# A change to a kernel

A Trainium2 kernel in raw Bass. Each change is traced through the code before it is run; then its result is given, and at the end why.

## The inputs

From the reference program:

~~~python
kernel_name = 'mk_prb_d4_jaxref_r8_775e81'
~~~

The reference program's inputs, by name, type and shape:

~~~text
L0_attn_inputs: float32 [16, 256, 128]
L0_attn_W_in: float32 [128, 512]
L0_attn_K_conv: float32 [4, 1, 256]
L0_attn_b_conv: float32 [256]
L0_attn_W_x: float32 [128, 96]
L0_attn_W_dt: float32 [64, 256]
L0_attn_b_dt: float32 [256]
L0_attn_A_log: float32 [256, 16]
L0_attn_D: float32 [256]
L0_attn_W_out: float32 [256, 128]
L0_attn_b_out: float32 [128]
L0_ffn_norm_weight: float32 [128]
L0_ffn_router_weight: float32 [16, 128]
L0_ffn_router_bias: float32 [16]
L0_ffn_fc1_weight: float32 [12, 512, 128]
L0_ffn_fc1_bias: float32 [12, 512]
L0_ffn_fc2_weight: float32 [12, 128, 512]
L0_ffn_fc2_bias: float32 [12, 128]
L0_ffn_constant_vectors: float32 [2, 128]
L1_attn_Wq: float32 [128, 128]
L1_attn_bq: float32 [128]
L1_attn_Wk: float32 [128, 128]
L1_attn_bk: float32 [128]
L1_attn_Wv: float32 [128, 128]
L1_attn_bv: float32 [128]
L1_attn_Wo: float32 [128, 128]
L1_attn_bo: float32 [128]
L1_ffn_w1: float32 [8, 352, 128]
L1_ffn_w2: float32 [8, 128, 352]
L1_ffn_w3: float32 [8, 352, 128]
L1_ffn_new_w1: float32 [1, 352, 128]
L1_ffn_new_w2: float32 [1, 128, 352]
L1_ffn_new_w3: float32 [1, 352, 128]
L1_ffn_gate_weight: float32 [8, 128]
L1_ffn_new_gate_weight: float32 [1, 128]
L1_ffn_gate_bias: float32 [1]
L2_attn_w_qkv: float32 [128, 384]
L2_attn_b_qkv: float32 [384]
L2_attn_a_q: float32 [8, 16]
L2_attn_b_q: float32 [16, 8]
L2_attn_a_v: float32 [8, 16]
L2_attn_b_v: float32 [16, 8]
L2_attn_w_proj: float32 [128, 128]
L2_attn_b_proj: float32 [128]
L2_ffn_ln_g: float32 [128]
L2_ffn_ln_b: float32 [128]
L2_ffn_attn_w: float32 [128, 128]
L2_ffn_attn_b: float32 [128]
L2_ffn_gate_w: float32 [128, 8]
L2_ffn_w1: float32 [8, 128, 512]
L2_ffn_b1: float32 [8, 512]
L2_ffn_w2: float32 [8, 512, 128]
L2_ffn_b2: float32 [8, 128]
L2_ffn_next_w: float32 [128, 128]
L2_ffn_next_b: float32 [128]
L3_attn_ln_g: float32 [128]
L3_attn_ln_b: float32 [128]
L3_attn_W_in: float32 [128, 640]
L3_attn_b_in: float32 [640]
L3_attn_W_out: float32 [256, 128]
L3_attn_b_out: float32 [128]
L3_attn_gamma_q: float32 [128]
L3_attn_beta_q: float32 [128]
L3_attn_gamma_k: float32 [128]
L3_attn_beta_k: float32 [128]
L3_ffn_wg: float32 [128, 8]
L3_ffn_w1: float32 [8, 128, 512]
L3_ffn_b1: float32 [8, 512]
L3_ffn_w2: float32 [8, 512, 128]
L3_ffn_b2: float32 [8, 128]
~~~

## The kernel

This version passes the check below. Parts that the changes do not touch are left out, as marked.

~~~python
from collections import namedtuple
from contextlib import ExitStack, contextmanager
import concourse.bass as bass
from concourse import mybir
F32 = mybir.dt.float32
BF16 = mybir.dt.bfloat16
I32 = mybir.dt.int32
ALU = mybir.AluOpType
ACT = mybir.ActivationFunctionType
AX_X = mybir.AxisListType.X
P = 128
D = 128
# ... lines 13 to 23 left out
DI, DS, DTR, TAPS = 256, 16, 64, 4
DC = DI // P
# ... lines 26 to 300 left out
def mamba_front(nc, g, t, u, gate_d, delta, bc_d, r, disp, ybuf, scattered, f):
# ... lines 302 to 308 left out
    with section(nc, "front", *ROUTE, "xz_ready", "gate_ready", "gate_out0", "gate_out1", "act_done", "biased",
                 "b_out_in", "near_in", "delta_in", "dt_ready", "dtx_done", "z_ready", "zb_done", "bc_done",
                 "bc_out0", "bc_out1", "abs_done", "exp_done", "ln_done", "delta_done", "neg_a") as s:
        gate = s.sb("gate", [P, 2, DC, T])
# ... lines 313 to 316 left out
        b_dt = s.sb("b_dt", [P, DC])
# ... lines 318 to 323 left out
        e = s.sb("e", [P, DC, N])
# ... lines 325 to 335 left out
        with nc.Block() as block:
# ... lines 337 to 373 left out
            def _(pe):
# ... lines 375 to 386 left out
                def steps(ch):
# ... lines 388 to 392 left out
                    for c in range(DC):
# ... lines 394 to 396 left out
                for b in range(BATCH):
# ... lines 398 to 406 left out
                    for c in range(DC):
# ... lines 408 to 412 left out
                    for c in range(DC):
# ... lines 414 to 424 left out
            def _(act):
# ... lines 426 to 437 left out
                for b in range(BATCH):
# ... lines 439 to 447 left out
                    for c in range(DC):
                        ins = nc.scalar.activation(u[:, c, b * T:(b + 1) * T], g.ps[:, 2 * p, c * T:(c + 1) * T],
                                                   ACT.Silu, bias=f.bc[:, c:c + 1])
                    ins.then_inc(s.act_done, 1)
                nc.scalar.preload_act_table_set("natural_log_exp_and_others")
                exponent(0)
                exponent(1)
                logarithm(0)
                absolute(BESIDE)
                exponent(2)
                logarithm(1)
                absolute(BESIDE + 1)
                for ch in range(3, NCH):
                    exponent(ch)
                    logarithm(ch - 1)
                    if ch == BESIDE:
                        absolute(BESIDE + 2)
                act.wait_ge(f.scan_in, 48)
                nc.scalar.activation(f.a_neg[:], f.a_neg[:], ACT.Exp).then_inc(s.neg_a, 1)
                logarithm(NCH - 1)
            @block.vector
            def _(dve):
                def take(ch):
                    dve.wait_ge(s.dt_ready, ch + 1)
                    if ch >= 2:
                        dve.wait_ge(s.z_ready, ch - 1)
                        dve.wait_ge(bc_out[ch % 2], ch // 2 * 16)
                    nc.vector.tensor_copy(dtx[:, ch % 2], g.ps[:, dt_bank(ch), :]).then_inc(s.dtx_done, 1)
                    nc.vector.tensor_copy(bc[:, ch % 2], g.ps[0:W, bc_bank(ch), :]).then_inc(s.bc_done, 1)
                def give(ch):
                    dve.wait_ge(s.z_ready, ch + 1)
                    for c in range(DC):
                        ins = nc.vector.tensor_scalar(delta[:, c, cols(ch)], g.ps[:, z_bank(ch) + c, :], b_dt[:, c:c + 1],
                                                      None, ALU.add)
                    ins.then_inc(s.zb_done, 1)
                def finish(ch):
                    dve.wait_ge(s.ln_done, ch + 1)
                    d = delta[:, :, cols(ch)]
                    nc.vector.scalar_tensor_tensor(out=d, in0=d, scalar=0.0, in1=e[:, :, cols(ch)],
                                                   op0=ALU.max, op1=ALU.add).then_inc(s.delta_done, 1)
                job.vector(dve)
                dve.wait_ge(s.b_out_in, 16)
                nc.vector.tensor_tensor(g.x[:], g.x[:], b_out[:, None, :].to_broadcast([P, NT, D]),
                                        ALU.add).then_inc(s.biased, 1)
                dve.wait_ge(s.delta_in, 64)
                take(0)
                for ch in range(1, BESIDE):
                    give(ch - 1)
                    take(ch)
                give(BESIDE - 1)
                take(BESIDE)
                take(BESIDE + 1)
                give(BESIDE)
                give(BESIDE + 1)
                take(BESIDE + 2)
                finish(0)
                finish(1)
                give(BESIDE + 2)
                for ch in range(2, NCH - 1):
                    finish(ch)
                dve.wait_ge(s.neg_a, 1)
                nc.vector.tensor_scalar(f.a_neg[:], f.a_neg[:], -1.0, None, ALU.mult).then_inc(s.neg_a, 1)
                finish(NCH - 1)
def mamba_scan(nc, g, t, u, gate_d, delta, bc_d, disp, ybuf, r, scattered, f):
    TT = 2 * T
    NB = N // TT
    NQ = NB * DS
    NU = NQ * DC
    DA, E0_BANK, BO, E1_BANK = 0, 4, 5, 7
    Y_BANK = (3, 6)
    PIECES = TT // P
    RING, HELD = 3, 4
    NE, CT = E0 - FIRST_MLP0, CAP0 // P
    W2, B1, B2, WN = FC * P, 2 * FC * P, 2 * FC * P + FC, 2 * FC * P + FC + D
    FIRST, SPACING = NT - SCATTERED_IN_FRONT + 3, 6
    TURN, UP0, UP1, DOWN0, DOWN1 = 0, 2, 4, 6, 7
    A_TURN, A_UP0, A_UP1 = 2, 4, 6
    GRP, SLOTS = 4, 4
    NGRP = NT // GRP
    Q_GATHER = FIRST + SPACING * (NE - 1) + 11
# ... lines 528 to 534 stand in the diff
        d_diag = s.sb("d_diag", [P, DC, P])
        exp_centre = s.sb("exp_centre", [P, 1])
        du = s.sb("du", [P, 2, DC, TT])
        b_rows = s.sb("b_rows", [P, HELD, TT])
        c_rows = s.sb("c_rows", [P, HELD, TT])
        hc = s.sb("hc", [P, RING, TT])
        yg = s.sb("yg", [P, DC, TT])
        gate = s.sb("gate", [P, DC, TT])
        ew = s.sb("ew", [P, 2, WN])
        exin = s.sb("exin", [P, 2, CT, D])
        ext = s.sb("ext", [P, CAP0])
        eht = s.sb("eht", [P, FC, CAP0])
        eyo = s.sb("eyo", [P, CT, D])
        free = g.xn_t[:].rearrange("p (k t) -> p k t", t=TT)
        bu, h = free[:, 0:HELD], free[:, HELD:HELD + 3]
        gb = g.xn[:].rearrange("p (j k i) d -> p j k i d", j=SLOTS, k=2)
        gathered = s.sems[:NGRP]
        weighted, weighted_bank = (s.weighted0, s.weighted1), (E0_BANK, E1_BANK)
        ew_in, ex_in = (s.ew_in0, s.ew_in1), (s.ex_in0, s.ex_in1)
        b_in, c_in = (s.b_in0, s.b_in1, s.b_in2, s.b_in3), (s.c_in0, s.c_in1, s.c_in2, s.c_in3)
        def span(b):
# ... lines 556 to 561 stand in the diff
        def due(q):
            if q < Q_GATHER:
                return 0
            return min(2 * NT, -(-(q - Q_GATHER + 1) * 2 * NT // (Q_LAST - 4 - Q_GATHER)))
        def combined_at(q):
            return range(due(q - 3) // (2 * GRP), due(q - 2) // (2 * GRP)) if 0 <= q < NQ else range(0)
        last_groups = range(due(NQ - 3) // (2 * GRP), NGRP)
        with nc.Block() as block:
            @block.sync
            def _(sp):
                def load_gate(b):
                    if b >= 1:
                        sp.wait_ge(s.yg_ready, b * DC)
                    sp.dma_start(gate[:], gate_d[:, :, span(b)]).then_inc(s.gate_in, 16)
                def load_b(q):
                    if q >= NQ:
                        return
                    b, n = divmod(q, DS)
                    if q >= HELD:
                        sp.wait_ge(s.bu_made, (q - HELD + 1) * DC)
                    sp.dma_start(b_rows[:, q % HELD], bc_d[:, n, span(b)].to_broadcast([P, TT])).then_inc(b_in[q % HELD], 16)
                def load_c(q):
                    if q >= NQ:
# ... lines 585 to 591 stand in the diff
                    if e >= 2:
                        sp.wait_ge(s.y_ready, e - 1)
                    sp.dma_start(ew[:, e % 2], t["f0_packed"][e]).then_inc(ew_in[e % 2], 16)
                def load_tokens(e):
                    if e >= 2:
                        sp.wait_ge(s.turned, e - 1)
                    sp.dma_start(exin[:, e % 2], disp[e * CAP0:(e + 1) * CAP0, :].rearrange("(t p) d -> p t d", p=P)
                                 ).then_inc(ex_in[e % 2], 16)
                def store_result(e):
                    sp.wait_ge(s.y_out, e + 1)
                    sp.dma_start(ybuf[e * CAP0:(e + 1) * CAP0, :].rearrange("(t p) d -> p t d", p=P),
                                 eyo[:]).then_inc(s.stored, 16)
                for q in range(HELD):
                    load_b(q)
                    load_c(q)
                load_gate(0)
                load_weights(0)
                load_weights(1)
                for q in range(NQ):
                    b, n = divmod(q, DS)
                    load_b(q + HELD)
                    load_c(q + HELD)
                    if q == FIRST - 2:
                        sp.wait_ge(scattered, 2 * NT * 16)
                        load_tokens(0)
                        load_tokens(1)
                    e = phase(q, TURN + 1)
                    if e is not None and e + 2 < NE:
                        load_tokens(e + 2)
                    e = phase(q, DOWN1 + 2)
                    if e is not None:
                        store_result(e)
                        if e + 2 < NE:
                            load_weights(e + 2)
                    if b >= 1 and n == 2:
                        load_gate(b)
            @block.gpsimd
            def _(pool):
                nc.gpsimd.memset(exp_centre[:], EXP_CENTRE).then_inc(s.zeroed, 1)
# ... lines 631 to 636 stand in the diff
                    if n == 0:
                        pool.wait_ge(s.stored, NE * 16)
                    if n % (2 * GRP) == 0 and j >= SLOTS:
                        for choice in range(2):
                            pool.wait_ge(weighted[choice], j - SLOTS + 1)
                    pool.indirect_dma_start(gb[:, j % SLOTS, k, i % GRP, :], None, ybuf,
                                            bass.IndirectOffsetOnAxis(ap=r.rows_i[:, k, i:i + 1], axis=0),
                                            bounds_check=ybuf.shape[0] - 1, oob_is_err=False).then_inc(gathered[j], 16)
                for c in range(DC):
                    inputs(0, c)
                for q in range(NQ):
                    b, n = divmod(q, DS)
                    if n == 0:
                        pool.wait_ge(s.du_ready, (b + 1) * DC)
                    pool.wait_ge(b_in[q % HELD], (q // HELD + 1) * 16)
                    for c in range(DC):
                        i = q * DC + c
                        if i >= HELD:
# ... lines 655 to 660 stand in the diff
                        i = SCATTERED_IN_FRONT + q
                        scatter(nc, pool, scattered, g.xn, disp, r, 2, range(i, i + 1))
                    for n in range(due(q - 1), due(q)):
                        fetch(n)
            @block.tensor
            def _(pe):
                def skip_term(b, c):
                    if b >= 1:
                        pe.wait_ge(s.yg_ready, (b - 1) * DC + c + 1)
                    if b == 0 and c == 0:
                        pe.wait_ge(s.skip_made, DC)
# ... lines 672 to 678 stand in the diff
                    if k == 0:
                        pe.wait_ge(s.yg_ready, (b + 1) * DC)
                        if b >= 1:
                            pe.wait_ge(s.o_taken, b)
                        if b == NB - 1:
                            pe.wait_ge(s.combined, 2 * NGRP)
                    out = g.ps[:, BO, k * D:(k + 1) * D]
                    for c in range(DC):
                        nc.tensor.matmul(out, yg[:, c, k * P:(k + 1) * P], w_out[:, c, :], start=(c == 0), stop=False)
                    nc.tensor.matmul(out, g.ident[:], g.x[:, b * PIECES + k, :], start=False,
                                     stop=True).then_inc(s.o_ready, 1)
                def expert(q, part):
                    for half, offset in ((0, DOWN0), (1, DOWN1)):
                        e = phase(q, offset)
                        if e is None:
                            continue
                        pe.wait_ge(s.act_done, (e + 1) * FC)
                        i = 2 * half + part
                        out = g.ps[:, E1_BANK, i * D:(i + 1) * D]
                        for f in range(FC):
                            ins = nc.tensor.matmul(out, eht[:, f, i * P:(i + 1) * P],
                                                   ew[:, e % 2, W2 + f * P:W2 + (f + 1) * P], start=(f == 0),
                                                   stop=(f == FC - 1))
                        if i == CT - 1:
                            ins.then_inc(s.y_ready, 1)
                    for half, offset in ((0, UP0), (1, UP1)):
                        e = phase(q, offset)
                        if e is None:
                            continue
                        if half == 0 and part == 0:
                            pe.wait_ge(ew_in[e % 2], (e // 2 + 1) * 16)
                            pe.wait_ge(s.xt_ready, e + 1)
                        if half == 0 and part == 1 and e >= 1:
                            pe.wait_ge(s.y_out, e)
                        if half == 1:
                            pe.wait_ge(s.act_done, e * FC + part + 1)
                        f = 2 * half + part
                        nc.tensor.matmul(g.ps[:, (E0_BANK, E1_BANK)[part], :], ew[:, e % 2, f * P:(f + 1) * P], ext[:],
                                         start=True, stop=True).then_inc(s.h_ready, 1)
                    e = phase(q, TURN)
                    if e is not None and part == 1:
                        pe.wait_ge(ex_in[e % 2], (e // 2 + 1) * 16)
                        if e >= 1:
                            pe.wait_ge(s.act_done, e * FC)
                        for i in range(CT):
                            ins = nc.tensor.transpose(g.ps[:, E0_BANK, i * P:(i + 1) * P], exin[:, e % 2, i, :],
                                                      g.ident[:])
                        ins.then_inc(s.turned, 1)
                for q in range(NQ):
                    b, n = divmod(q, DS)
                    if n == 1:
                        skip_term(b, 1)
                    if q >= 1:
                        sum_states(2 * q - 1)
                    expert(q, 0)
                    if n == 0:
                        skip_term(b, 0)
                    sum_states(2 * q)
                    if b >= 1 and 2 <= n < 2 + PIECES:
                        project(b - 1, n - 2)
                    expert(q, 1)
                sum_states(NU - 1)
                for k in range(PIECES):
                    project(NB - 1, k)
            @block.scalar
            def _(act):
                act.wait_ge(s.zeroed, 2)
                def decay(i):
                    q, c = divmod(i, DC)
                    b, n = divmod(q, DS)
                    if i >= RING:
                        act.wait_ge(s.scan_done, i - RING + 1)
                    nc.scalar.activation(inner(g.ps[:, DA + i % RING, :]), inner(delta[:, c, span(b)]), ACT.Exp,
                                         scale=a_neg[:, c, n:n + 1], bias=exp_centre[:]).then_inc(s.da_ready, 1)
                def take_out(b):
                    act.wait_ge(s.o_ready, (b + 1) * PIECES)
                    nc.scalar.copy(rows(g.x[:, b * PIECES:(b + 1) * PIECES, :]), g.ps[:, BO, :]).then_inc(s.o_taken, 1)
                def expert(q):
                    e = phase(q, A_TURN)
                    if e is not None:
                        act.wait_ge(s.turned, e + 1)
                        if e >= 1:
                            act.wait_ge(s.h_ready, e * FC)
                        nc.scalar.copy(ext[:], g.ps[:, E0_BANK, :]).then_inc(s.xt_ready, 1)
                    for half, offset in ((0, A_UP0), (1, A_UP1)):
                        e = phase(q, offset)
                        if e is None:
                            continue
                        for f, at in ((2 * half, E0_BANK), (2 * half + 1, E1_BANK)):
                            act.wait_ge(s.h_ready, e * FC + f + 1)
                            if e >= 1 and f == 0:
                                act.wait_ge(s.y_ready, e)
                            nc.scalar.activation(eht[:, f, :], g.ps[:, at, :], ACT.Gelu,
                                                 bias=ew[:, e % 2, B1 + f:B1 + f + 1]).then_inc(s.act_done, 1)
                def weigh(j, k):
                    act.wait_ge(gathered[j], 2 * GRP * 16)
                    if j == 0:
                        act.wait_ge(s.y_out, NE)
                    else:
                        act.wait_ge(s.combined, 2 * (j - 1) + k + 1)
                    for i in range(GRP):
                        ins = nc.scalar.activation(g.ps[:, weighted_bank[k], i * D:(i + 1) * D],
                                                   gb[:, j % SLOTS, k, i, :], ACT.Copy,
                                                   scale=r.w[:, k, j * GRP + i:j * GRP + i + 1])
                    ins.then_inc(weighted[k], 1)
                def skip_scale(c):
                    nc.scalar.activation(d_diag[:, c, :], g.ident[:], ACT.Copy,
                                         scale=d_col[:, c:c + 1]).then_inc(s.skip_made, 1)
                for q in range(NQ):
                    b, n = divmod(q, DS)
                    decay(2 * q)
                    if q == 0:
                        for c in range(DC):
                            skip_scale(c)
                    for j in combined_at(q - 1):
                        weigh(j, 1)
                    decay(2 * q + 1)
                    if b >= 1 and n == 2 + PIECES:
                        take_out(b - 1)
                    expert(q)
                    for j in combined_at(q):
                        weigh(j, 0)
                for j in combined_at(NQ - 1):
                    weigh(j, 1)
                for j in last_groups:
                    for k in range(2):
                        weigh(j, k)
                take_out(NB - 1)
            @block.vector
            def _(dve):
                v = nc.vector
                v.memset(g.ps[:, DA:DA + RING, :].rearrange("p k (n t) -> p (k n) t", t=T)[:, :, 0:1], 0.0
                         ).then_inc(s.zeroed, 1)
                def unit(i):
# ... lines 813 to 822 stand in the diff
                    v.tensor_tensor(hc[:, i % RING], h[:, i % 3], c_rows[:, q % HELD], ALU.mult).then_inc(s.hc_ready, 1)
                def gated(b, c):
                    dve.wait_ge(s.sum_done, ((b + 1) * DS - 1) * DC + c + 1)
                    if c == 0:
                        dve.wait_ge(s.gate_in, (b + 1) * 16)
                        if b >= 1:
                            dve.wait_ge(s.o_ready, b * PIECES)
                    v.tensor_tensor(yg[:, c], g.ps[:, Y_BANK[c], :], gate[:, c], ALU.mult).then_inc(s.yg_ready, 1)
                def take_result(e):
                    dve.wait_ge(s.y_ready, e + 1)
                    if e >= 1:
                        dve.wait_ge(s.stored, e * 16)
                    v.tensor_tensor(eyo[:], g.ps[:, E1_BANK, :].rearrange("p (t d) -> p t d", d=D),
                                    ew[:, e % 2, None, B2:B2 + D].to_broadcast([P, CT, D]), ALU.add).then_inc(s.y_out, 1)
                def combine(j, k):
                    dve.wait_ge(weighted[k], j + 1)
                    n = 2 * j + k
                    if n:
                        dve.wait_ge(s.combined, n)
                    dve.wait_ge(s.o_taken, min((j + 1) * GRP // PIECES, NB - 1))
                    xs = rows(g.x[:, j * GRP:(j + 1) * GRP, :])
                    v.tensor_tensor(xs, g.ps[:, weighted_bank[k], :], xs, ALU.add).then_inc(s.combined, 1)
                for q in range(NQ):
                    b, n = divmod(q, DS)
                    unit(2 * q)
                    if b >= 1 and n == 0:
                        gated(b - 1, 0)
                    e = phase(q, DOWN1 + 1)
                    if e is not None:
                        take_result(e)
                    for j in combined_at(q - 1):
                        combine(j, 0)
                    unit(2 * q + 1)
                    if b >= 1 and n == 0:
                        gated(b - 1, 1)
                    for j in combined_at(q - 1):
                        combine(j, 1)
                for j in combined_at(NQ - 1):
                    for k in range(2):
                        combine(j, k)
                for j in last_groups:
                    for k in range(2):
                        combine(j, k)
                for c in range(DC):
                    gated(NB - 1, c)
SCATTERED_IN_FRONT = 28
def scatter(nc, pool, done, src, disp, r, top, tiles=range(NT)):
    for i in tiles:
        for k in range(top):
            pool.indirect_dma_start(disp, bass.IndirectOffsetOnAxis(ap=r.scat_i[:, k, i:i + 1], axis=0),
                                    src[:, i, :], None, bounds_check=disp.shape[0] - 1,
                                    oob_is_err=False).then_inc(done, 16)
ROUTE = ("r_in", "r_iota", "r_step", "r_shift", "r_exp", "r_chosen", "r_pos", "r_placed", "r_done")
def routing(nc, g, s, sb, t, title, n_exp, top, cap, first, r, banks=(1, 2), scale=None):
    E, K = n_exp, top
    LB, (POS, TOT) = 7, banks
    biased = title in ("route0", "route1")
    bias = r.bias if title == "route0" else sb("bias", [P, E])
    rev = sb("rev", [P, E])
    lg = sb("lg", [P, NT, E])
    p = sb("p", [P, NT, E])
    tmp = sb("tmp", [P, NT, E])
    oh = sb("onehot", [P, K, NT, E])
    chosen = sb("chosen", [P, NT, E], BF16)
    mx = sb("mx", [P, NT])
    val = sb("val", [P, K, NT])
    rm = sb("rm", [P, K, NT])
    sm = sb("sm", [P, NT])
    tot = sb("tot", [P, E, NT])
    inc = sb("inc", [P, E, NT])
    cont = sb("cont", [P, E, NT])
    pos = sb("pos", [P, NT, E])
    slot = sb("slot", [P, K, NT])
    keep = sb("keep", [P, K, NT])
    scat = sb("scat", [P, K, NT])
    cnt = sb("cnt", [P, E])
    cnt_i = sb("cnt_i", [P, E], I32)
    n_tiles = sb("n_tiles", [P, E])
    ends = sb("ends", [P, E])
    ones_e = sb("ones_e", [P, E])
# ... lines 903 to 1257 left out
def gated_and_experts(nc, g, t, out, disp, ybuf, r):
# ... lines 1259 to 1265 left out
    HELD = 3
# ... lines 1267 to 1271 left out
    with section(nc, "gau", *ROUTE, *names, "w_in", "xs_ready", "turned", "xt_ready",
                 "z_ready", "u_ready", "v_ready", "z_done", "u_done", "v_done", "vb_done", "scaled", "qk_ready",
                 "s_ready", "relu_done", "a_ready", "o_ready", "g_ready", "f_ready", "f_taken", "x_step", "biased", "marked", "cleared", "scattered",
# ... lines 1275 to 1311 left out
        exin = s.sb("exin", [P, HELD, CT, ROW])
# ... lines 1313 to 1325 left out
        with nc.Block() as block:
            @block.sync
            def _(sp):
# ... lines 1329 to 1331 left out
                def load_tokens(e):
                    if e >= HELD:
                        for p in range(2):
                            sp.wait_ge(stored[p], landed(p, e - HELD + 1))
                    sp.dma_start(exin[:, e % HELD], disp[e * CAP3:(e + 1) * CAP3, :].rearrange("(t p) d -> p t d", p=P)
                                 ).then_inc(ex_in[e % HELD], 16)
                sp.wait_ge(s.scattered, NT * 16)
                for e in range(HELD):
                    load_tokens(e)
                for e in range(E3):
                    if e + 2 < E3:
                        load_weights(e + 2)
                    if e + HELD < E3:
                        load_tokens(e + HELD)
# ... lines 1346 to 1359 left out
            def _(pool):
# ... lines 1361 to 1372 left out
                for c in range(NC):
                    lo, n = CUTS[c % 2]
                    pool.wait_ge(s.y_out, c + 1)
                    for i in range(n):
                        place = exin[:, c // 2 % HELD, lo + i, ID:ID + 1].bitcast(I32)
# ... lines 1378 to 1380 left out
            def _(pe):
# ... lines 1382 to 1425 left out
                def values(b):
# ... lines 1427 to 1435 left out
                    ins.then_inc(s.o_ready, 1)
# ... lines 1437 to 1443 left out
                def turn_tokens(c):
# ... lines 1445 to 1448 left out
                    pe.wait_ge(ex_in[e % HELD], (e // HELD + 1) * 16)
# ... lines 1450 to 1453 left out
                    for i in range(n):
                        ins = nc.tensor.transpose(g.ps[:, TY_BANK, i * P:(i + 1) * P], exin[:, e % HELD, lo + i, 0:D],
# ... lines 1456 to 1509 left out
            def _(act):
# ... lines 1511 to 1542 left out
                def silu_v(b):
# ... lines 1544 to 1546 left out
                    if b >= 2:
                        act.wait_ge(s.o_ready, b - 1)
# ... lines 1549 to 1585 left out
            def _(dve):
# ... lines 1587 to 1590 left out
                def attend(b):
# ... lines 1592 to 1594 left out
                    if b >= 1:
                        dve.wait_ge(s.o_ready, b)
# ... lines 1597 to 1618 left out
                def gated(b):
                    dve.wait_ge(s.o_ready, b + 1)
# ... lines 1621 to 1770 left out
def attention(nc, g, title, prologue, project, wv, bv, wo, bo, q_parts, k_parts, causal, scale, moe=None, disp=None,
# ... lines 1772 to 1776 left out
    RING = 4
# ... lines 1778 to 1797 left out
    with section(nc, title, *names, *PROJECT, "w_in", "filled", "ones_set", "consts", "biased", "qk_in0", "qk_in1", "qk_in2", "qk_in3",
                 "mx_in0", "mx_in1", "m_ready", "m_taken", "m_step", "nm_ready", "turned_nm", "mt_ready",
                 "s_ready", "p_ready", "pv_done", "o_taken", "ot_turned", "r_step", "n_done", "back_turned",
# ... lines 1801 to 1867 left out
        pr = s.sb("pr", [P, RING, 2, W])
# ... lines 1869 to 1888 left out
        def last_sums():
            return range(sum(len(due_sums(step)) for step in steps), 2 * NT) if moe else []
# ... lines 1891 to 1900 left out
        with nc.Block() as block:
# ... lines 1902 to 1954 left out
            def _(pe):
# ... lines 1956 to 2007 left out
                def values(gi, k):
                    b, jg = divmod(gi, NG)
                    if k == 0:
                        if jg == 0:
                            pe.wait_ge(s.vx_ready, b + 1)
                        if gi >= 1:
                            pe.wait_ge(s.o_taken, gi)
                        pe.wait_ge(s.p_ready, 2 * gi + 2)
                    q0 = k * P if causal else 0
                    for r in range(4):
                        i, half = 2 * gi + r // 2, r % 2
                        ins = nc.tensor.matmul(g.ps[r * 32:(r + 1) * 32, O_BANK, q0:T],
                                               vx[:, b % 2, k, 4 * jg + r, :],
                                               pr[:, i % RING, half, k * T:k * T + T - q0],
# ... lines 2022 to 2024 left out
                def turn_outputs(b, q):
                    pe.wait_ge(s.o_taken, (b + 1) * NG)
# ... lines 2027 to 2066 left out
                for step in steps:
                    b, j = divmod(step, PAIRS)
                    if (moe or dense) and step == MID:
                        pe.wait_ge(s.m_taken, MID + LEAD)
                        pe.wait_ge(s.p_ready, MID)
                        pe.wait_ge(s.o_taken, MID // 2 - 1)
# ... lines 2073 to 2091 left out
            def _(act):
# ... lines 2093 to 2096 left out
                def exponent(i):
                    act.wait_ge(s.s_ready, i + 1)
                    if i >= RING:
                        act.wait_ge(s.pv_done, i // 2 - 1)
                    at = 2 * s_slot(i)
                    nc.scalar.activation(pr[:, i % RING], g.ps[:, at:at + 2, 0:W], ACT.Exp,
                                         scale=scale).then_inc(s.p_ready, 1)
                def take_outputs(gi):
                    act.wait_ge(s.pv_done, gi + 1)
                    nc.scalar.copy(ot[:, gi // NG % 2, gi % NG, :], g.ps[:, O_BANK, 0:T]).then_inc(s.o_taken, 1)
# ... lines 2107 to 2462 left out
def layer0(nc, g, t, x_in):
    with ExitStack() as l:
# ... lines 2465 to 2467 left out
        gate_d = nc.dram_tensor("gate0", (P, DC, N), F32, kind="Internal").ap()
        bc_d = nc.dram_tensor("states0", (1, 2 * DS, N), F32, kind="Internal").ap()
        m = l.enter_context(section(nc, "moe0", "scattered", "taps_in", "taps_scaled", "scan_in", "bias_in"))
        u = l.enter_context(nc.sbuf_tensor("u", [P, DC, N], F32))
        delta = l.enter_context(nc.sbuf_tensor("delta", [P, DC, N], F32))
# ... lines 2473 to 2482 left out
        f.a_neg = l.enter_context(nc.sbuf_tensor("a_neg", [P, DC, DS], F32))
        f.d_col = l.enter_context(nc.sbuf_tensor("d_col", [P, DC], F32))
        f.w_out = l.enter_context(nc.sbuf_tensor("w_out_m", [P, DC, D], F32))
        with ExitStack() as c:
            f.bc = c.enter_context(nc.sbuf_tensor("b_conv", [P, DC], F32))
# ... lines 2488 to 2517 left out
        g.before = sb("before", [P, P], BF16)
# ... lines 2519 to 2531 left out
def layouts(i):
# ... lines 2533 to 2546 left out
    o["m_a_log"] = c(np.asarray(i["L0_attn_A_log"]).reshape(DC, P, DS).transpose(1, 0, 2))
    o["m_d"] = cols(i["L0_attn_D"])
    o["m_w_out"] = c(np.asarray(i["L0_attn_W_out"]).reshape(DC, P, D).transpose(1, 0, 2))
# ... lines 2550 to 2621 left out
~~~

## The check

Each version is built for the chip and then run in the instruction-level simulator with its race detector on. The run must end, and the outputs must be finite and agree with the reference within bounds. A version can fail by a data race, a semaphore race, a deadlock, NaN or inf, wrong values, a read of memory that it has not written, or a refusal by the build. The simulator fills memory that was never written with NaN and refuses most reads of bytes that still belong to an earlier tile.

## Change 1, to the kernel above

~~~diff
--- before.py
+++ after.py
@@ -528,7 +528,7 @@
     Q_LAST = NQ - 3
     names = [f"gathered{j}" for j in range(NGRP)]
     with section(nc, "scan", *names, "skip_made", "zeroed", "du_ready", "bu_made",
-                 "da_ready", "scan_done", "hc_ready", "sum_done", "yg_ready", "o_ready", "o_taken",
+                 "da_ready", "scan_done", "hc_ready", "hc_pool", "sum_done", "yg_ready", "o_ready", "o_taken",
                  "gate_in", "b_in0", "b_in1", "b_in2", "b_in3", "c_in0", "c_in1", "c_in2", "c_in3", "ew_in0", "ew_in1", "ex_in0", "ex_in1", "turned", "xt_ready", "h_ready",
                  "act_done", "y_ready", "y_out", "stored", "weighted0", "weighted1", "combined") as s:
         a_neg, d_col, w_out = f.a_neg, f.d_col, f.w_out
@@ -556,6 +556,12 @@
             return slice(b * TT, (b + 1) * TT)
         def inner(ap):
             return ap.rearrange("p (k t) -> p k t", t=T)[:, :, 1:T]
+        def by_pool(i):
+            return i % 8 == 7
+        def read_by_pool(i):
+            return sum(by_pool(k) for k in range(i))
+        def read_by_vector(i):
+            return i - read_by_pool(i)
         def phase(q, offset):
             e, rest = divmod(q - FIRST - offset, SPACING)
             return e if rest == 0 and 0 <= e < NE else None
@@ -585,7 +591,9 @@
                         return
                     b, n = divmod(q, DS)
                     if q >= HELD:
-                        sp.wait_ge(s.hc_ready, (q - HELD + 1) * DC)
+                        sp.wait_ge(s.hc_ready, read_by_vector((q - HELD + 1) * DC))
+                        if read_by_pool((q - HELD + 1) * DC):
+                            sp.wait_ge(s.hc_pool, read_by_pool((q - HELD + 1) * DC))
                     sp.dma_start(c_rows[:, q % HELD], bc_d[:, DS + n, span(b)].to_broadcast([P, TT])
                                  ).then_inc(c_in[q % HELD], 16)
                 def load_weights(e):
@@ -631,6 +639,14 @@
                 def inputs(b, c):
                     nc.gpsimd.tensor_tensor(du[:, b % 2, c], delta[:, c, span(b)], u[:, c, span(b)],
                                             ALU.mult).then_inc(s.du_ready, 1)
+                def read_out(i):
+                    q = i // DC
+                    pool.wait_ge(s.scan_done, i + 1)
+                    pool.wait_ge(c_in[q % HELD], (q // HELD + 1) * 16)
+                    if i >= RING:
+                        pool.wait_ge(s.sum_done, i - RING + 1)
+                    nc.gpsimd.tensor_tensor(hc[:, i % RING], h[:, i % 3], c_rows[:, q % HELD],
+                                            ALU.mult).then_inc(s.hc_pool, 1)
                 def fetch(n):
                     i, k = divmod(n, 2)
                     j = i // GRP
@@ -655,6 +671,8 @@
                             pool.wait_ge(s.scan_done, i - HELD + 1)
                         nc.gpsimd.tensor_tensor(bu[:, i % HELD], b_rows[:, q % HELD], du[:, b % 2, c],
                                                 ALU.mult).then_inc(s.bu_made, 1)
+                        if i >= 2 and by_pool(i - 2):
+                            read_out(i - 2)
                     if n in (5, 9) and b + 1 < NB:
                         inputs(b + 1, (n - 5) // 4)
                     if q < NT - SCATTERED_IN_FRONT:
@@ -672,7 +690,10 @@
                     nc.tensor.matmul(g.ps[:, Y_BANK[c], :], d_diag[:, c, :], u[:, c, span(b)], start=True, stop=False)
                 def sum_states(i):
                     q, c = divmod(i, DC)
-                    pe.wait_ge(s.hc_ready, i + 1)
+                    if by_pool(i):
+                        pe.wait_ge(s.hc_pool, read_by_pool(i + 1))
+                    else:
+                        pe.wait_ge(s.hc_ready, read_by_vector(i + 1))
                     nc.tensor.matmul(g.ps[:, Y_BANK[c], :], g.ident[:], hc[:, i % RING], start=False,
                                      stop=(q % DS == DS - 1)).then_inc(s.sum_done, 1)
                 def project(b, k):
@@ -813,10 +834,14 @@
                     q, c = divmod(i, DC)
                     dve.wait_ge(s.da_ready, i + 1)
                     dve.wait_ge(s.bu_made, i + 1)
+                    if i >= 3 and by_pool(i - 3):
+                        dve.wait_ge(s.hc_pool, read_by_pool(i - 2))
                     v.tensor_tensor_scan(h[:, i % 3], g.ps[:, DA + i % RING, :], bu[:, i % HELD], 0.0,
                                          ALU.mult, ALU.add).then_inc(s.scan_done, 1)
+                    if by_pool(i):
+                        return
                     dve.wait_ge(s.scan_done, i + 1)
-                    if c == 0:
+                    if c == 0 or by_pool(i - 1):
                         dve.wait_ge(c_in[q % HELD], (q // HELD + 1) * 16)
                     if i >= RING:
                         dve.wait_ge(s.sum_done, i - RING + 1)
~~~

### Trace

1. The hunks, in order.
 - Names: a semaphore `hc_pool` is added to the "scan" section.
 - Helpers: `by_pool(i)` is true for i % 8 == 7. `read_by_pool(i)` counts such units below i, and `read_by_vector(i)` counts the rest.
 - `load_c` on SP: the wait on `hc_ready` becomes two waits, on `hc_ready` and `hc_pool`. It touches `c_rows[:, q % 4]`.
 - `read_out(i)` on GpSimd: reads `h[:, i % 3]` and `c_rows[:, q % 4]`, writes `hc[:, i % 3]`, increments `hc_pool`.
 - GpSimd loop: after the `bu` product of unit i, `read_out(i - 2)` is called if that unit belongs to GpSimd.
 - `sum_states` on PE: waits on one of the two semaphores.
 - `unit` on VectorE: a wait on `hc_pool` before the scan, an early return for GpSimd units, and a changed condition for the `c_in` wait.

2. Which units move? DC = 256 // 128 = 2 and DS = 16, so i = 2q + c. The condition i % 8 == 7 means c = 1 and q % 4 == 3: units 7, 15, 23, 31 and so on. NQ = NB * 16 and NU = NB * 32, so NU is a multiple of 8 whatever NB is. The last unit, NU - 1, is 7 modulo 8 and is a moved unit.

3. Is the operand legal on GpSimd? `h` and `bu` are both slices of `free`, a view of `g.xn_t`. GpSimd already writes `bu` there, `hc` and `c_rows` come from `s.sb`, and the scan's PSUM operand stays on VectorE. The Trainium skill's page on PSUM says GpSimd cannot touch PSUM at all; `read_out` names no `g.ps`. This closes.

4. Does `load_c` free its slot correctly? Load q = 4 reuses slot 0, last read by units 0 and 1. The wait is `read_by_vector(2)` = 2 on `hc_ready`, and `read_by_pool(2)` = 0 skips the second wait. Load q = 7 reuses slot 3, read by units 6 and 7. `read_by_vector(8)` = 7 and `read_by_pool(8)` = 1, so both readers have finished. For the last load, q = NQ - 1, the bound is 2(NQ - 4) = NU - 8, and `read_by_pool` gives NU/8 - 1. That value matters again in steps 9 and 11.

5. First trip of `read_out`, unit 7. GpSimd makes `bu` 9 after `pool.wait_ge(s.scan_done, 6)`, then calls `read_out(7)`. It waits for `scan_done` 8, `c_in[3]` at 16 and `sum_done` at 5.
 - The `h` slot is 1, written by scan 7; `scan_done` 8 covers it, since VectorE is the only incrementer and works in order.
 - The `hc` slot is 1, last read by PE for unit 4; `sum_done` 5 covers that read.
 - `c_rows` slot 3 cannot be reloaded until `hc_pool` reaches 1, by step 4.
 Could the wait for scan 7 form a cycle? Scan 7 needs `bu_made` 8, already issued on GpSimd, and `da_ready` 8, where decay 7 needs `scan_done` 5. `sum_done` 5 needs only units 0 to 4. No cycle appears here.

6. Does VectorE overwrite `h` too early? Scan 10 writes `h` slot 1. At i = 10, `by_pool(7)` holds, and the line `dve.wait_ge(s.hc_pool, read_by_pool(i - 2))` waits for `read_by_pool(8)` = 1, which is the completion of `read_out(7)`. GpSimd issues `read_out(7)` before `bu` 10, and unit 10 needs `bu` 10 anyway, so the new wait asks for nothing later in GpSimd's order. VectorE's write of `hc` slot 1 at unit 10 waits `sum_done` 8, which follows PE's read of unit 7. Both closed.

7. Does the early return lose a `c_in` wait? Only c = 1 units return, and unit 8 has c = 0, so `if c == 0 or by_pool(i - 1)` still waits there. Unit 6 waited for row 3 itself. On PE, `sum_states(7)` waits `hc_pool` 1, and `sum_states(8)` waits `read_by_vector(9)` = 8, the eighth VectorE product (units 0 to 6, then 8). The counts match.

8. Last trip: who performs `read_out(NU - 1)`? The call sits inside GpSimd's loop over q and c, under `if i >= 2 and by_pool(i - 2):`. The largest i is NU - 1, so the largest candidate is i - 2 = NU - 3, which is 5 modulo 8. The last call is therefore made at i = NU - 7, for unit NU - 9. Unit NU - 1 would need i = NU + 1. After the c loop the printed GpSimd code holds only `inputs`, the scatter and `fetch(n)` inside the q loop, and then `@block.tensor` follows; no call drains the tail.

9. Does VectorE do that product instead? `unit(NU - 1)` issues the scan and then meets `if by_pool(i): return`, which is true. The product is issued by neither engine. The total of `hc_pool` increments is NU/8 - 1.

10. Who waits for it? PE's tail runs `sum_states(NU - 1)`, which takes the first branch: `pe.wait_ge(s.hc_pool, read_by_pool(i + 1))` asks for `read_by_pool(NU)` = NU/8. With NB = 1 for illustration, four increments are asked for (units 7, 15, 23, 31) and three are made. The value never arrives, and `sum_done` stops at NU - 1. VectorE's `gated(NB - 1, 1)` waits for `sum_done` at (NB * 16 - 1) * 2 + 2 = NU and stops too. PE's `project(NB - 1, 0)` never runs, and ScalarE's `take_out(NB - 1)` waits for `o_ready` for ever.

11. Could something fail earlier? SP's greatest wait on `hc_pool` is NU/8 - 1, which is met. VectorE's last wait is at i = NU - 6, for unit NU - 9, also met. Each `hc_pool` wait has one ordered incrementer, so no semaphore race is seen. GpSimd's `fetch` waits lie before `bu` products that VectorE already needed, and the `read_out` of a unit comes one q later than its `bu`; no earlier cycle was found.

12. Weighing: slot reuse and counts hold in the steady state. The missing last `read_out` is certain on every schedule, since NU is a multiple of 8. The forecast is that PE hangs on `hc_pool` at the final `sum_states`, with VectorE and ScalarE waiting behind it.

Verdict before the run: it deadlocks (chance of passing: 2 in 100).

### Result

The version deadlocked.

~~~text
DeadlockException: Deadlock detected!
simulate(): machine quiescent with 11 timeline(s) still parked — deadlock:
  Core 0: PE is stuck at I-4128 (Matmult, kernel.py:697): scan_hc_pool (Sem124) is 31 and must be >= 32. Everything found on this core that adds to it has run; PL I-3053 (TensorTensor, kernel.py:648) is the last in program order.
  Core 0: SP is stuck at I-6668 (EventSemaphore, just after kernel.py:597): barrier_Pool_Activation_PE_DVE_SP_release (Sem97) is 0 and must be >= 1. PL I-6671 (EventSemaphore, just before kernel.py:54) would add 4, but comes 1 instruction after I-6670, where PL is stuck; 17 more instructions would add to it.
  Core 0: DVE is stuck at I-6655 (TensorTensor, kernel.py:855): scan_sum_done (Sem125) is 255 and must be >= 256. PE I-4128 (Matmult, kernel.py:697) would add 1, but PE is stuck at it.
  Core 0: PL is stuck at I-6670 (EventSemaphore, just before kernel.py:54): barrier_Pool_Activation_PE_DVE_SP_gather (Sem96) is 1 and must be >= 4. ACT I-6661 (Drain, just after kernel.py:776) would add 1, but comes 2 instructions after I-4911, where ACT is stuck; 70 more instructions would add to it.
  Core 0: ACT is stuck at I-4911 (TensorCopy, kernel.py:776): scan_o_ready (Sem127) is 28 and must be >= 32. PE I-4134 (Matmult, kernel.py:709) w
~~~

## Trying a fix

Step 8 found it: `scan_hc_pool` at 31, with 32 wanted by PE's last `sum_states`, is NU/8 - 1 against NU/8 for NU = 256. The `i - 2` call omits `read_out(255)`; GpSimd must issue it after its q loop, since `unit(255)` returns early.

~~~diff
--- before.py
+++ after.py
@@ -681,4 +681,5 @@
                     for n in range(due(q - 1), due(q)):
                         fetch(n)
+                read_out(NU - 1)
             @block.tensor
             def _(pe):
~~~

The tail call waits for `scan_done` 256, `c_in[3]` at 512 and `sum_done` 253, none of which needs unit 255's product, and supplies the 32nd increment. PE then reaches `sum_done` 256, which frees VectorE's `gated` and ScalarE's `take_out`. GpSimd already ended its loop in the failed run. No buffer is added. The remaining risk is a race or wrong value that the deadlock hid, but slot reuse and counts hold. Chance of passing: 93 in 100.

The patched version passed the check.

The run confirms that the missing product was the whole failure: with the tail call the version ends with correct values and no race reported; it was not run on a chip. The patch cures the fault, because GpSimd now issues unit 255's product and its increment. It adds one product and no order beyond that product's own waits, and every moved unit stays on GpSimd. No other printed place needs the same mend.

## Why change 1 failed

The deciding rule comes from the code's counts: a wait for at least a count needs increments in the program that add up to it, so a call that lags its loop by two units needs its own tail when one of the last two units is a moved one, as unit 255 is. PE has one, `sum_states(NU - 1)` after its loop; GpSimd had none. Before the change, `unit` on VectorE issued scan and product in one call, so no unit could fall off the end. A chip would hang too, since no instruction adds the missing increment (not run).

The trace in hindsight. Step 8 decided it, and steps 9 and 10 turned it into the exact shortfall. Step 10 used NB = 1 only for illustration; the message implies NB = 8. The first result confirms the waits named for VectorE and ScalarE, and bears out step 11's view that no earlier cycle stops the run. The patched version's pass also agrees with steps 4 to 7: slot reuse and counts hold under the simulator for units at 7 modulo 8. No deciding step rested on left-out lines.

To carry over. When work is moved to another engine with a lag inside that engine's loop, check that the last moved index plus the lag still falls inside the loop, or that a call after the loop covers it, and count the increments made against the final wait.
